# A change to a kernel

A Trainium2 kernel in raw Bass. Each change is traced through the code before it is run; then its result is given, and at the end why.

## The inputs

From the reference program:

~~~python
kernel_name = 'mk_metaformer_d1_conv_nchw2048_r4_c02cf1'
_drawn_inputs = setup_inputs
def setup_inputs(seed: int=0):
    np.random.seed(seed)
    _w = jnp.asarray
    def _rec_inputs():
        import jax
        import jax.numpy as jnp
        _gk = jax.random.key(seed)
        x = -0.0002221 + 1 * jax.random.normal(jax.random.fold_in(_gk, 1), (16, 512, 24, 8), jnp.float32)
        return x
    x = _rec_inputs()
    def _L0_conv_setup():
        import jax, jax.numpy as jnp
        from jax import lax
        import numpy as np
        B, C, H, W = (16, 512, 24, 8)
        CR = C // 8
        key = jax.random.key(seed)
        k1, k2, k3, k4 = jax.random.split(key, 4)
        x = jax.random.normal(k1, (B, C, H, W), dtype=jnp.float32)
        fc1_w = jax.random.normal(k2, (CR, C), dtype=jnp.float32) * (1.0 / np.sqrt(C))
        fc2_w = jax.random.normal(k3, (C, CR), dtype=jnp.float32) * (1.0 / np.sqrt(CR))
        sa_w = jax.random.normal(k4, (1, 2, 7, 7), dtype=jnp.float32) * 0.1
        return {'x': x, 'fc1_w': fc1_w, 'fc2_w': fc2_w, 'sa_w': sa_w}
    _L0_conv_all = _L0_conv_setup()
    _L0_conv_in = {k: v for k, v in _L0_conv_all.items() if k in ('fc1_w', 'fc2_w', 'sa_w')}
    del _L0_conv_all
    def _L0_ffn_setup():
        import jax, jax.numpy as jnp
        import numpy as np
        EPS = 1e-05
        def _bitlinear(x, w):
            rms = jax.lax.rsqrt(jnp.maximum(jnp.mean(w * w), EPS))
            w_quant = jnp.clip(jnp.round(w * rms), -1.0, 1.0) / rms
            w_quant = jax.lax.stop_gradient(w_quant - w) + w
            scale = 127.0 / jnp.maximum(jnp.max(jnp.abs(x), axis=-1, keepdims=True), EPS)
            x_quant = jnp.clip(jnp.round(x * scale), -128.0, 127.0) / scale
            x_quant = jax.lax.stop_gradient(x_quant - x) + x
            return jnp.einsum('bsd,fd->bsf', x_quant, w_quant)
        key = jax.random.key(seed)
        k1, k2, k3 = jax.random.split(key, 3)
        n_embd, d_ff = (512, 2048)
        B, S = (4, 512)
        x = jax.random.normal(k1, (B, S, n_embd), dtype=jnp.float32)
        w1 = jax.random.normal(k2, (d_ff, n_embd), dtype=jnp.float32) * 0.02
        w2 = jax.random.normal(k3, (n_embd, d_ff), dtype=jnp.float32) * 0.02
        return {'x': x, 'w1': w1, 'w2': w2}
    _L0_ffn_all = _L0_ffn_setup()
    _L0_ffn_in = {k: v for k, v in _L0_ffn_all.items() if k in ('w1', 'w2')}
    del _L0_ffn_all
    return {'x': x, 'L0_conv_fc1_w': _L0_conv_in['fc1_w'], 'L0_conv_fc2_w': _L0_conv_in['fc2_w'], 'L0_conv_sa_w': _L0_conv_in['sa_w'], 'L0_ffn_w1': _L0_ffn_in['w1'], 'L0_ffn_w2': _L0_ffn_in['w2']}
def setup_inputs(seed=0):
    import zlib
    import numpy as np
    out = dict(_drawn_inputs(seed))
    spreads = {}
    factors = {}
    for name, (base, spread) in spreads.items():
        noise = np.random.default_rng([zlib.crc32(name.encode()), seed]).standard_normal(out[name].shape)
        drawn = base * np.exp(spread * noise) if base else spread * noise
        out[name] = jnp.asarray(drawn.astype(out[name].dtype))
    for name, factor in factors.items():
        out[name] = (out[name] * factor).astype(out[name].dtype)
    return out
~~~

## The kernel

This version passes the check below. Parts that the changes do not touch are left out, as marked.

~~~python
import concourse.bass as bass
from concourse import mybir
from contextlib import ExitStack
def metaformer_kernel(nc, x, fc1_w, fc2_w, sa_w, w1, w2, out):
    f32, f16, bf16 = mybir.dt.float32, mybir.dt.float16, mybir.dt.bfloat16
    ALU, ACT, AX = mybir.AluOpType, mybir.ActivationFunctionType, mybir.AxisListType
    B, C, H, W = x.shape
    F = w1.shape[0]
    J = fc1_w.shape[0]
    KS = sa_w.shape[2]
    HALO = KS // 2
    P = 128
    IMG = H * W
    TOK = 2 * IMG
    NT = TOK // P
    NC = C // P
    NF = F // P
    FB = F // 512
    NP = B // 2
    ROWS = P // W
    SPLIT = IMG - P
# ... lines 22 to 24 left out
    MAGIC = 1.5 * 2 ** 23 + 0x6600
    x_v = x.rearrange("b (k p) h w -> b p k (h w)", p=P)
    out_v = out.rearrange("b (k p) h w -> b p k (h w)", p=P)
    ctx = ExitStack()
    with ctx:
        def sb(name, shape, dt=f32):
            return ctx.enter_context(nc.sbuf_tensor(name, shape, dt))
        def pb(name, shape, dt=f32):
            return ctx.enter_context(nc.psum_tensor(name, shape, dt))
        def sem(name):
            return ctx.enter_context(nc.semaphore(name))
        w1_room = sb("w1_room", [P, NF * C])
        w1_raw = w1_room[:, :].rearrange("p (k c) -> p k c", c=C)
        w2_raw = sb("w2_raw", [P, NC, F])
        w1T = sb("w1T", [P, NC, F], f16)
        w2T = sb("w2T", [P, NF, C], f16)
# ... lines 41 to 44 left out
        w_sq = sb("w_sq", [P, 2, 4])
        w_sum = sb("w_sum", [P, 2])
        w_ms = sb("w_ms", [P, 2])
        w_rms = sb("w_rms", [P, 2])
        w_unit = sb("w_unit", [P, 2])
        inv_n = sb("inv_n", [P, P])
        half_pow = sb("half_pow", [P, NT])
# ... lines 52 to 54 left out
        TAPS = KS * W
        DIAG0 = P
# ... lines 57 to 65 stand in the diff
        v1 = sb("v1", [P, NT, C])
# ... lines 67 to 73 left out
        out_sb = [w1_room[:, 2 * F + i * NC * TOK:2 * F + (i + 1) * NC * TOK].rearrange("p (k t) -> p k t", k=NC)
# ... lines 75 to 85 stand in the diff
        ca = sb("ca", [P, NC, 2])
        ca_r1 = sb("ca_r1", [P, NC, 2])
# ... lines 88 to 94 stand in the diff
        mv2 = [sb(f"mv2_{i}", [P, 2]) for i in range(2)]
# ... lines 96 to 106 left out
        ps_h = [pb(f"ps_h{i}", [P, 512]) for i in range(2)]
        ps_t = [pb(f"ps_t{i}", [P, 1024], f16) for i in range(2)]
        ps_o = pb("ps_o", [P, 512])
# ... lines 110 to 120 stand in the diff
        w2_loaded = [sem(f"w2_loaded{i}") for i in range(4)]
        fc_loaded = sem("fc_loaded")
        taps_loaded = sem("taps_loaded")
        out_stored = [sem(f"out_stored{i}") for i in range(2)]
# ... lines 125 to 141 stand in the diff
        w_odd_ready = sem("w_odd_ready")
        w_unit_ready = sem("w_unit_ready")
        vector_step = sem("vector_step")
        pool_step = sem("pool_step")
        waits_passed = sem("waits_passed")
        x_turned = sem("x_turned")
        xt_ready = sem("xt_ready")
        stats1_ready = sem("stats1_ready")
        rs1_ready = sem("rs1_ready")
# ... lines 151 to 158 stand in the diff
        ca_tanh_ready = sem("ca_tanh_ready")
# ... lines 160 to 163 left out
        scaled = sem("scaled")
        summed = sem("summed")
        conv_done = sem("conv_done")
        sg_tanh_ready = sem("sg_tanh_ready")
# ... lines 168 to 172 left out
        xq_ready = sem("xq_ready")
# ... lines 174 to 179 left out
        o_done = sem("o_done")
        res_ready = sem("res_ready")
        res_turned = sem("res_turned")
        out_ready = sem("out_ready")
        block = ctx.enter_context(nc.Block())
        class Pair:
            def __init__(self, j, c):
                self.j, self.c, self.par = j, c, c % 2
            def at(self, k, more=0):
                return self.j * (2 * k) + (k * self.c + more)
            def half(self, k, more=0):
                return self.j * k + (k * (self.c // 2) + more)
            def plus(self, d):
                return Pair(self.j, self.c + d)
        class Tile:
            def __init__(self, pair, s):
                self.pair, self.s = pair.plus(s // NT), s % NT
                self.par = (self.pair.par * NT + self.s) % 2
            def at(self, k=1, more=0):
                return self.pair.at(NT * k, self.s * k + more)
# ... lines 200 to 225 stand in the diff
            return ap.bitcast(f16).rearrange("p (c two) -> p c two", two=2)[:, :, 0]
        def tile_cols(s):
            return slice(s * P, (s + 1) * P)
        @block.sync
        def _(sp):
            def load_x(pair, source=None):
                wait(sp, x_turned, pair.at(NT, -NT))
                for i in range(2):
                    src = x_v[pair.at(2, i) if source is None else source * 2 + i]
                    sp.dma_start(x_in[pair.par][:, :, i * IMG:(i + 1) * IMG], src).then_inc(x_loaded[pair.par], 16)
            def store_out(pair):
                wait(sp, out_ready, pair.at(NT, NT))
                for i in range(2):
# ... lines 239 to 245 stand in the diff
                sp.dma_start(w1_raw[:, 4 * i:4 * i + 4, :], w1_v[:, 4 * i:4 * i + 4, :]).then_inc(w1_loaded[i], 16)
            load_x(Pair(0, 1))
            for i in range(4):
                sp.dma_start(w2_raw[:, i, :], w2_v[:, i, :]).then_inc(w2_loaded[i], 16)
# ... lines 250 to 261 left out
            for par in range(2):
                sp.wait_ge(out_stored[par], 32 * NP // 2 + 32)
        @block.gpsimd
        def _(pool):
            made = [0]
# ... lines 267 to 279 stand in the diff
                                   pattern=[[-1, P]], channel_multiplier=1).then_inc(consts_ready, 1)
            pool.affine_select(out=diagonal[:, :], in_=diagonal[:, :], compare_op=ALU.not_equal, fill=1.0,
                               base=-DIAG0, pattern=[[1, DIAG0 + TAPS + P]],
                               channel_multiplier=-1).then_inc(consts_ready, 1)
            pool.affine_select(out=img_pick[:, 0:IMG], in_=img_pick[:, 0:IMG], compare_op=ALU.is_ge, fill=0.0,
# ... lines 285 to 291 stand in the diff
                                   ALU.mult, ALU.add).then_inc(taps_ready, 1)
                pool.tensor_scalar(taps[:, 1, w:w + 1], taps_rev[:, 1, W - 1 - w:W - w], 1.0, 0.0,
                                   ALU.mult, ALU.add).then_inc(taps_ready, 1)
# ... lines 295 to 300 left out
                def link(self, ins):
                    self.done += 1
                    ins.then_inc(pool_step, 1)
                    pool.wait_ge(pool_step, self.j * self.turn + self.done)
# ... lines 305 to 352 left out
            body(Pair(0, 6), False, True)
# ... lines 354 to 374 stand in the diff
                copy(ca_tanh[:, :, :], fc2_ps, ca_tanh_ready, ACT.Tanh, scale=0.5)
            def copy_caT(pair):
                wait(act, ca_turned, pair.at(1, 1))
                wait(act, ca_spread, pair.at(NT))
# ... lines 379 to 391 stand in the diff
                copy(xq[tile.pair.par][:, tile.s, :, :],
                     front16[bank][:, 0:C].rearrange("p (k q) -> p k q", k=NC), xq_ready, bias=-F16_ZERO)
            def gelu(tile):
                wait(act, q1_ready, tile.at(1, 1))
                wait(act, h_turned, tile.at(2, -2))
                for b in range(FB):
                    wait(act, h_done, tile.at(FB, b + 1))
# ... lines 399 to 405 stand in the diff
                         ps_t[i][:, :].rearrange("p (k q) -> p k q", q=P), hq_ready, bias=-F16_ZERO)
            def copy_out(tile, bank):
                wait(act, res_turned, tile.at(1, 1))
# ... lines 409 to 421 stand in the diff
                    copy(weight_dst(k, n), weight_src(k, n), w_even_ready, bias=-F16_ZERO)
            act.wait_ge(fc_turned, 1)
# ... lines 424 to 455 stand in the diff
                    if normalise or s < NT - 2:
                        gelu(Tile(pair, s + 2))
# ... lines 458 to 463 stand in the diff
                    if attend and s == 2:
# ... lines 465 to 481 left out
        def _(dve):
# ... lines 483 to 485 left out
                def link(self, ins):
                    self.done += 1
                    ins.then_inc(vector_step, 1)
                    dve.wait_ge(vector_step, self.j * self.turn + self.done)
# ... lines 490 to 497 left out
            def normalise1(tile):
# ... lines 499 to 505 stand in the diff
                wait(dve, v1_turned, pair.at(NC, k + 1))
                if k == 0:
# ... lines 508 to 516 stand in the diff
                link(dve.tensor_scalar(hid_r[:, :], fc1_ps, 0.0, None, ALU.max))
                dve.tensor_tensor(hid[:, :], hid_r[:, 0:2], hid_r[:, 2:4], ALU.add).then_inc(hid_ready, 1)
            def split_gate(pair):
                wait(dve, ca_tanh_ready, pair.at(1, 1))
                wait(dve, ca_turned, pair.at(1))
                link(dve.tensor_scalar(ca[:, :, :], ca_tanh[:, :, :], 0.5, 0.5, ALU.mult, ALU.add))
                link(dve.tensor_copy(ca_split[:, :, :, 0], ca[:, :, :]))
                link(dve.tensor_tensor(ca_r1[:, :, :], ca[:, :, :], ca_split[:, :, :, 0], ALU.subtract))
                link(dve.tensor_copy(ca_split[:, :, :, 1], ca_r1[:, :, :]))
                dve.tensor_tensor(ca_split[:, :, :, 2], ca_r1[:, :, :], ca_split[:, :, :, 1],
                                  ALU.subtract).then_inc(ca_ready, 1)
# ... lines 528 to 539 stand in the diff
            def add_and_centre(tile):
                par, s = tile.pair.par, tile.s
                t_tile, c = t[par][:, s, :], cen[tile.par]
                wait(dve, scaled, tile.at(1, 1))
# ... lines 544 to 581 left out
            def weight_scale(k):
                dve.wait_ge(squares_done, 4 * k + 4)
                dve.tensor_reduce(w_sum[:, k:k + 1], w_sq[:, k, :], AX.X, ALU.add).then_inc(w_sum_ready, 1)
                dve.wait_ge(ms_ready, k + 1)
                dve.tensor_scalar(w_ms[:, k:k + 1], ms_ps[:, k:k + 1], EPS, None, ALU.max).then_inc(w_ms_ready, 1)
# ... lines 587 to 595 stand in the diff
            def copy_weights(k):
                for n in range(1, 8, 2):
# ... lines 598 to 650 stand in the diff
# ... lines 651 to 658 left out
                    if normalise:
                        add_and_centre(Tile(nxt, s))
# ... lines 661 to 678 stand in the diff
# ... lines 679 to 685 left out
# ... lines 686 to 716 stand in the diff
            def fc2(pair):
                wait(pe, hid_ready, pair.at(1, 1))
                for k in range(NC):
                    last = pe.matmul(fc2_ps[:, k, :], fc2T[:, tile_cols(k)], hid[:, :], start=True, stop=True)
                last.then_inc(fc2_done, 1)
            def turn_ca(pair):
                wait(pe, ca_ready, pair.at(1, 1))
                for k in range(NC):
                    last = pe.transpose(caT_ps[0:6, tile_cols(k)],
                                        ca_split[:, k, :, :].rearrange("p i j -> p (i j)"), idb[:, :])
# ... lines 727 to 753 stand in the diff
                    wait(pe, g_ready, tile.at(FB, b - 1))
                    for k in range(NC):
                        last = pe.matmul(ps_h[b % 2][:, :], xq[tile.pair.par][:, tile.s, k, :],
                                         w1T[:, k, b * 512:(b + 1) * 512], start=(k == 0), stop=(k == NC - 1))
                    last.then_inc(h_done, 1)
# ... lines 759 to 766 left out
            def ffn_out(tile, halves=(0, 1)):
                for i in halves:
# ... lines 769 to 771 left out
                    for k in range(i * NF // 2, (i + 1) * NF // 2):
                        last = pe.matmul(ps_o[:, :], hq[tile.par][:, k, :], w2T[:, k, :],
                                         start=(k == 0), stop=(k == NF - 1))
                    if i == 1:
# ... lines 776 to 794 stand in the diff
                    for m in range(8):
                        c, f = weight_block(k, n, m)
                        src = raw[:, f, tile_cols(c)] if k == 0 else raw[:, c, tile_cols(f)]
# ... lines 798 to 801 left out
            for k in range(NC):
                last = pe.transpose(ps_o[:, k * J:(k + 1) * J], fc1_raw[:, tile_cols(k)], id32[0:J, 0:J])
            last.then_inc(fc_turned, 1)
            for k in range(NC):
# ... lines 806 to 864 stand in the diff
                a = turn_res(Tile(pair, 0), 0, a)
                if attend:
                    b = turn_v1(att, 0, 1, b)
                    a = turn_v1(att, 1, 0, a)
# ... lines 869 to 889 stand in the diff
                if attend:
# ... lines 891 to 916 left out
def kernel(**inputs):
# ... lines 918 to 923 left out
    for name in _INS:
        a = _np.ascontiguousarray(inputs[name])
        arrays[f"in_{name}"] = a
        args.append(nc.dram_tensor(f"in_{name}", a.shape, _mybir.dt.from_np(a.dtype), kind="ExternalInput").ap())
    shape = inputs["x"].shape
    args.append(nc.dram_tensor("out_0", shape, _mybir.dt.float32, kind="ExternalOutput").ap())
# ... lines 930 to 932 left out
~~~

## The check

Each version is built for the chip and then run in the instruction-level simulator with its race detector on. The run must end, and the outputs must be finite and agree with the reference within bounds. A version can fail by a data race, a semaphore race, a deadlock, NaN or inf, wrong values, a read of memory that it has not written, or a refusal by the build. The simulator fills memory that was never written with NaN and refuses most reads of bytes that still belong to an earlier tile.

## Change 1, to the kernel above

~~~diff
--- before.py
+++ after.py
@@ -57,9 +57,9 @@
         diagonal = sb("diagonal", [TAPS, DIAG0 + TAPS + P])
         taps_rev = sb("taps_rev", [TAPS, 2, W])
         taps = sb("taps", [TAPS, 2, W])
-        BLOCKS = [(i, o) for o in range(NT) for i in range(NT) if abs(i - o) <= 1]
-        conv_mat = sb("conv_mat", [P, len(BLOCKS), 2, P])
-        img_mean = sb("img_mean", [P, NT, 2])
+        band = sb("band", [P, 3, 2, 3 * ROWS, W], bf16)
+        band_mid = sb("band_mid", [P, 3, 2, ROWS, W], bf16)
+        band_r1 = sb("band_r1", [P, 2, ROWS + 2 * HALO, W])
         img_pick = sb("img_pick", [6, TOK], bf16)
         x_in = [sb(f"x_in{i}", [P, NC, TOK]) for i in range(2)]
         xt = [sb(f"xt{i}", [P, NT, C]) for i in range(2)]
@@ -75,11 +75,16 @@
                   for i in range(2)]
         junk = sb("junk", [P, F], bf16)
         junk_p = sb("junk_p", [P, C], bf16)
+        junk_m = sb("junk_m", [P, 2, IMG], bf16)
+        magic = sb("magic", [P, 1])
         st1 = sb("st1", [P, NT, 6])
         mv1 = sb("mv1", [P, NT, 2])
         ve1 = sb("ve1", [P, NT])
         rs1 = sb("rs1", [P, NT])
         pooled = sb("pooled", [P, NC, 4])
+        stat_r1 = sb("stat_r1", [P, NT, 2])
+        stat_split = sb("stat_split", [P, NT, 2, 3], bf16)
+        conv_sum = sb("conv_sum", [P, NT])
         hid_r = sb("hid_r", [J, 4])
         hid = sb("hid", [J, 2])
         ca_tanh = sb("ca_tanh", [P, NC, 2])
@@ -88,7 +93,7 @@
         ca_r2 = sb("ca_r2", [P, NC, 2])
         ca_split = sb("ca_split", [P, NC, 2, 3], bf16)
         caT = sb("caT", [6, C], bf16)
-        ch_stat = [sb(f"ch_stat{i}", [P, 2, NT]) for i in range(2)]
+        ch_stat = [sb(f"ch_stat{i}", [P, NT, 2]) for i in range(2)]
         sg_tanh = [sb(f"sg_tanh{i}", [P, NT]) for i in range(2)]
         sg = [sb(f"sg{i}", [P, NT]) for i in range(2)]
         st2 = sb("st2", [P, 6])
@@ -110,11 +115,11 @@
         front = [pb(f"front{i}", [P, 512]) for i in range(2)]
         small = pb("small", [P, 512])
         front16 = [b[:, :].bitcast(f16) for b in front]
-        avg_ps = small[:, 0:2 * NC].rearrange("p (k i) -> p k i", i=2)
         fc1_ps = small[0:J, 16:20]
         fc2_ps = small[:, 32:32 + 2 * NC].rearrange("p (k i) -> p k i", i=2)
-        conv_ps = small[:, 48:48 + NT]
-        ms_ps = small[:, 64:66]
+        conv_ps = small[:, 48:48 + 3 * NT].rearrange("p (o j) -> p o j", j=3)
+        ms_ps = ps_o[:, 4 * P - 2:4 * P]
+        band_ps = ps_h[0][:, 0:(ROWS + 2 * HALO) * 2 * W]
         caT_ps = small[:, 128:128 + C // 2].bitcast(bf16)
         x_loaded = [sem(f"x_loaded{i}") for i in range(2)]
         w1_loaded = [sem(f"w1_loaded{i}") for i in range(4)]
@@ -125,17 +130,18 @@
         consts_ready = sem("consts_ready")
         masks_ready = sem("masks_ready")
         taps_zeroed = sem("taps_zeroed")
-        conv_zeroed = sem("conv_zeroed")
+        band_zeroed = sem("band_zeroed")
         fc_turned = sem("fc_turned")
         fc_ready = sem("fc_ready")
         taps_ready = sem("taps_ready")
-        conv_placed = sem("conv_placed")
-        conv_mat_ready = sem("conv_mat_ready")
+        band_placed = sem("band_placed")
+        band_ready = sem("band_ready")
         squares_done = sem("squares_done")
         w_sum_ready = sem("w_sum_ready")
         ms_ready = sem("ms_ready")
         w_ms_ready = sem("w_ms_ready")
         w_rms_ready = sem("w_rms_ready")
+        w_scaled = sem("w_scaled")
         w_rounded = sem("w_rounded")
         w_turned = sem("w_turned")
         w_even_ready = sem("w_even_ready")
@@ -151,8 +157,9 @@
         normed = sem("normed")
         v1_turned = sem("v1_turned")
         max_ready = sem("max_ready")
-        avg_done = sem("avg_done")
-        pooled_ready = sem("pooled_ready")
+        mean_ready = sem("mean_ready")
+        stat_ready = sem("stat_ready")
+        conv_sum_ready = sem("conv_sum_ready")
         fc1_done = sem("fc1_done")
         hid_ready = sem("hid_ready")
         fc2_done = sem("fc2_done")
@@ -200,26 +207,22 @@
         def wait(eng, semaphore, value):
             if not isinstance(value, int) or value > 0:
                 eng.wait_ge(semaphore, value)
-        CONV_PARTS = [((0, 0), (0, ROWS), 0, 0), ((2, 2), (2 * ROWS, 3 * ROWS), 0, ROWS * 2 * W),
-                      ((1, 1), (ROWS, 2 * ROWS), 1, 0)]
-        for n, (i, o) in enumerate([(0, 1), (1, 0), (1, 2), (2, 1)]):
-            first_row = o * ROWS if i < o else (o + 1) * ROWS - HALO
-            CONV_PARTS.append(((i, o), (first_row, first_row + HALO), 1, (ROWS + n * HALO) * 2 * W))
-        def conv_cuts(i, o, rows):
-            if (i, o) == (1, 1):
-                return [(rows[0], H, slice(0, SPLIT)), (H, rows[1], slice(SPLIT, P))]
-            return [(rows[0], rows[1], slice(0, P))]
         def weight_block(k, n, m):
-            return (n // 2, n % 2 * 8 + m) if k == 0 else (m % NC, 2 * n + m // NC)
+            return (m // 2, 2 * n + m % 2) if k == 0 else (n // 2, n % 2 * 8 + m)
         def weight_dst(k, n):
             if k == 0:
-                return w1T[:, n // 2, n % 2 * 1024:(n % 2 + 1) * 1024]
-            return w2T[:, 2 * n:2 * n + 2, :].rearrange("p a c -> p (a c)")
+                return w1T[:, :, 2 * n * P:(2 * n + 2) * P]
+            return w2T[:, n % 2 * 8:(n % 2 + 1) * 8, tile_cols(n // 2)]
         def weight_src(k, n):
-            return ps_t[n % 2][:, :]
+            return ps_t[n % 2][:, :].rearrange("p (a b) -> p a b", b=2 * P if k == 0 else P)
+        def quarter(k, raw, i):
+            return raw[:, 4 * i:4 * i + 4, :] if k == 0 else raw[:, i, :]
         XQ_BANK = [1, 1, 0]
         OUT_BANK = 0
-        TURN = 2 * (NT * (7 + 3 + 1) + 6)
+        TURN = 2 * (NT * (7 + 3 + 1) + 9)
+        def wait_all(eng, pairs):
+            for semaphore, value in pairs:
+                wait(eng, semaphore, value)
         def steady(eng):
             eng.sem_inc(waits_passed, 1)
         def low_halves(ap):
@@ -239,7 +242,13 @@
                     sp.dma_start(out_v[pair.at(2, i)], out_sb[pair.par][:, :, i * IMG:(i + 1) * IMG]).then_inc(out_stored[pair.par], 16)
             for par in range(2):
                 sp.sem_inc(out_stored[par], 32)
-            load_x(Pair(0, 0))
+            sp.wait_ge(taps_zeroed, 1)
+            for wi in range(W):
+                first = max(0, wi + HALO - (W - 1))
+                last = min(KS - 1, wi + HALO)
+                slot = (W - 1) - (wi + HALO - first)
+                sp.dma_start(taps_rev[wi:TAPS:W, :, slot:slot + last - first + 1],
+                             sa_w[0, :, :, first:last + 1].rearrange("c d k -> d c k")).then_inc(taps_loaded, 16)
             w1_v = w1.rearrange("(k p) c -> p k c", p=P)
             w2_v = w2.rearrange("(k p) f -> p k f", p=P)
             for i in range(4):
@@ -267,13 +276,12 @@
             def step(ins):
                 made[0] += 1
                 ins.then_inc(pool_step, 1)
+            pool.memset(taps_rev[:, :, :], 0.0).then_inc(taps_zeroed, 1)
             for m in (id32, id16, idb):
                 step(pool.memset(m[:, :], 0.0))
             step(pool.memset(diagonal[:, :], 0.0))
             step(pool.memset(img_pick[:, :], 1.0))
-            pool.memset(half_pow[:, :], -0.5).then_inc(pool_step, 1)
-            made[0] += 1
-            pool.memset(taps_rev[:, :, :], 0.0).then_inc(taps_zeroed, 1)
+            step(pool.memset(half_pow[:, :], -0.5))
             pool.wait_ge(pool_step, made[0])
             for m in (id32, id16, idb):
                 pool.affine_select(out=m[:, :], in_=m[:, :], compare_op=ALU.not_equal, fill=1.0, base=0,
@@ -285,7 +293,8 @@
                                base=2, pattern=[[0, IMG]], channel_multiplier=-1).then_inc(consts_ready, 1)
             pool.affine_select(out=img_pick[:, IMG:TOK], in_=img_pick[:, IMG:TOK], compare_op=ALU.is_ge, fill=0.0,
                                base=-3, pattern=[[0, IMG]], channel_multiplier=1).then_inc(consts_ready, 1)
-            pool.memset(conv_mat[:, :, :, :], 0.0).then_inc(conv_zeroed, 1)
+            pool.memset(band[:, :, :, :, :], 0.0).then_inc(band_zeroed, 1)
+            pool.memset(band_mid[:, :, :, :, :], 0.0).then_inc(band_zeroed, 1)
             pool.wait_ge(taps_loaded, 16 * W)
             for w in range(W):
                 pool.tensor_scalar(taps[:, 0, w:w + 1], taps_rev[:, 0, W - 1 - w:W - w], 1.0 / C, 0.0,
@@ -354,21 +363,24 @@
             body(Pair(0, 7), False, False)
         @block.scalar
         def _(act):
+            for i in range(2):
+                act.dma_start(x_in[0][:, :, i * IMG:(i + 1) * IMG], x_v[i]).then_inc(x_loaded[0], 16)
             act.dma_start(fc1_raw[:, :], fc1_w).then_inc(fc_loaded, 16)
             act.dma_start(fc2_raw[:, :, :], fc2_w.rearrange("(k p) j -> p k j", p=P)).then_inc(fc_loaded, 16)
-            act.wait_ge(taps_zeroed, 1)
-            for wi in range(W):
-                first = max(0, wi + HALO - (W - 1))
-                last = min(KS - 1, wi + HALO)
-                slot = (W - 1) - (wi + HALO - first)
-                act.dma_start(taps_rev[wi:TAPS:W, :, slot:slot + last - first + 1],
-                              sa_w[0, :, :, first:last + 1].rearrange("c d k -> d c k")).then_inc(taps_loaded, 16)
             def copy(out_ap, in_ap, signal, func=ACT.Copy, **more):
                 act.activation(out_ap, in_ap, func, **more).then_inc(signal, 1)
             def copy_x(tile, bank):
                 wait(act, x_turned, tile.at(1, 1))
                 wait(act, q1_ready, tile.at(1, 1 - 2 * NT))
                 copy(xt[tile.pair.par][:, tile.s, :], front[bank][:, :], xt_ready)
+            def token_mean(pair, k, bank):
+                wait(act, max_ready, pair.at(NC, k + 1))
+                if k == 0:
+                    wait(act, fc1_done, pair.at(1))
+                for i in range(2):
+                    wait(act, mean_ready, pair.at(2 * NC, 2 * k + i - 1))
+                    copy(junk_m[:, i, :], front[bank][:, i * IMG:(i + 1) * IMG], mean_ready, scale=1.0 / IMG,
+                         accum_out=pooled[:, k, 2 + i:3 + i])
             def gate_channels(pair):
                 wait(act, fc2_done, pair.at(1, 1))
                 wait(act, ca_ready, pair.at(1))
@@ -379,13 +391,13 @@
                 copy(caT[:, :], caT_ps[0:6, :], caT_ready)
             def sum_channels(tile):
                 wait(act, scaled, tile.at(1, 1))
-                wait(act, conv_done, tile.pair.at(1, -1))
+                wait(act, stat_ready, tile.pair.at(1, -1))
                 wait(act, summed, tile.at())
                 copy(junk_p[:, :], pv[tile.pair.par][:, tile.s, :], summed,
-                     accum_out=ch_stat[tile.pair.par][:, 0, tile.s:tile.s + 1])
+                     accum_out=ch_stat[tile.pair.par][:, tile.s, 0:1])
             def gate_tokens(pair):
-                wait(act, conv_done, pair.at(1, 1))
-                copy(sg_tanh[pair.par][:, :], conv_ps, sg_tanh_ready, ACT.Tanh, scale=0.5)
+                wait(act, conv_sum_ready, pair.at(1, 1))
+                copy(sg_tanh[pair.par][:, :], conv_sum[:, :], sg_tanh_ready, ACT.Tanh, scale=0.5)
             def copy_xq(tile, bank):
                 wait(act, xq_turned, tile.at(1, 1))
                 wait(act, h_done, tile.at(FB, FB - NT * FB))
@@ -399,7 +411,6 @@
                     copy(g[tile.par][:, b * 512:(b + 1) * 512], ps_h[b % 2][:, :], g_ready, ACT.Gelu,
                          scale=s1[tile.pair.par][:, tile.s:tile.s + 1])
             def copy_hq(tile):
-                wait(act, o_done, tile.at(1, -1))
                 for i in range(2):
                     wait(act, h_turned, tile.at(2, i + 1))
                     copy(hq[tile.par][:, i * NF // 2:(i + 1) * NF // 2, :],
@@ -409,13 +420,17 @@
                 wait(act, out_stored[tile.pair.par], tile.pair.half(32, 32))
                 copy(out_sb[tile.pair.par][:, :, tile_cols(tile.s)],
                      front[bank][:, :].rearrange("p (k q) -> p k q", k=NC), out_ready)
-            def squares(k, raw, loaded):
-                for i in range(4):
+            def squares(k, raw, loaded, quarters):
+                for i in quarters:
                     act.wait_ge(loaded[i], 16)
                     wait(act, squares_done, 4 * k + i)
-                    src = raw[:, 4 * i:4 * i + 4, :] if k == 0 else raw[:, i, :]
                     dst = junk[:, :].rearrange("p (a b) -> p a b", b=C) if k == 0 else junk[:, :]
-                    copy(dst, src, squares_done, ACT.Square, accum_out=w_sq[:, k, i:i + 1])
+                    copy(dst, quarter(k, raw, i), squares_done, ACT.Square, accum_out=w_sq[:, k, i:i + 1])
+            def scale_weights(k, raw):
+                act.wait_ge(w_rms_ready, k + 1)
+                for i in (1, 3):
+                    copy(quarter(k, raw, i), quarter(k, raw, i), w_scaled, ACT.Identity, scale=w_rms[:, k:k + 1],
+                         bias=magic[:, 0:1])
             def copy_weights(k):
                 for n in range(0, 8, 2):
                     act.wait_ge(w_turned, 8 * k + n + 1)
@@ -424,32 +439,42 @@
             copy(fc1T[:, :, :], ps_o[:, 0:NC * J].rearrange("p (k j) -> p k j", k=NC), fc_ready)
             act.wait_ge(fc_turned, 2)
             copy(fc2T[:, :], front[0][0:J, :], fc_ready)
-            pair0, pair1 = Pair(0, 0), Pair(0, 1)
+            pair0, pair1, pair2 = Pair(0, 0), Pair(0, 1), Pair(0, 2)
             for s in range(NT):
                 copy_x(Tile(pair0, s), s % 2)
+            for k in range(NC):
+                token_mean(pair0, k, k % 2)
             gate_channels(pair0)
             copy_caT(pair0)
+            squares(0, w1_raw, w1_loaded, (0, 1))
             for s in range(NT):
                 sum_channels(Tile(pair0, s))
-            squares(0, w1_raw, w1_loaded)
+            squares(0, w1_raw, w1_loaded, (2, 3))
             gate_tokens(pair0)
+            act.wait_ge(masks_ready, 2)
+            scale_weights(0, w1_raw)
             copy_weights(0)
-            for s in range(NT):
-                copy_xq(Tile(pair0, s), s % 2)
+            copy_xq(Tile(pair0, 0), 0)
+            squares(1, w2_raw, w2_loaded, (0, 1))
             gelu(Tile(pair0, 0))
-            squares(1, w2_raw, w2_loaded)
-            for s in range(NT):
-                copy_x(Tile(pair1, s), s % 2)
+            copy_xq(Tile(pair0, 1), 1)
+            copy_xq(Tile(pair0, 2), 0)
+            squares(1, w2_raw, w2_loaded, (2, 3))
+            for s in range(NT):
+                copy_x(Tile(pair1, s), (s + 1) % 2)
+            gelu(Tile(pair0, 1))
+            scale_weights(1, w2_raw)
             copy_weights(1)
             copy_hq(Tile(pair0, 0))
-            gelu(Tile(pair0, 1))
+            for k in range(NC):
+                token_mean(pair1, k, k % 2)
             gate_channels(pair1)
             copy_caT(pair1)
             for s in range(NT):
                 sum_channels(Tile(pair1, s))
+            for s in range(NT):
+                copy_x(Tile(pair2, s), (s + 1) % 2)
             gate_tokens(pair1)
-            for s in range(NT):
-                copy_x(Tile(Pair(0, 2), s), (s + 1) % 2)
             def body(pair, attend, normalise):
                 nxt, att, fresh = pair.plus(1), pair.plus(2), pair.plus(3)
                 for s in range(NT):
@@ -458,6 +483,9 @@
                     copy_out(Tile(pair, s), OUT_BANK)
                     if normalise or s < NT - 1:
                         copy_hq(Tile(pair, s + 1))
+                    if attend and s == 0:
+                        for k in range(NC):
+                            token_mean(att, k, (k + 1) % 2)
                     if attend and s == 1:
                         gate_channels(att)
                         copy_caT(att)
@@ -499,7 +527,7 @@
                 if tile.s == 0:
                     wait(dve, stats1_ready, tile.pair.at(NT, NT))
                     wait(dve, rs1_ready, tile.pair.at(1, 1))
-                    wait(dve, avg_done, tile.pair.at(1))
+                    wait(dve, v1_turned, tile.pair.at(NC))
                 dve.tensor_scalar(v1[:, tile.s, :], xt[tile.pair.par][:, tile.s, :], mv1[:, tile.s, 0:1],
                                   rs1[:, tile.s:tile.s + 1], ALU.subtract, ALU.mult).then_inc(normed, 1)
             def token_max(pair, k, bank):
@@ -508,9 +536,6 @@
                     wait(dve, fc1_done, pair.at(1))
                 dve.tensor_reduce(pooled[:, k, 0:2], front[bank][:, 0:TOK].rearrange("p (i t) -> p i t", i=2),
                                   AX.X, ALU.max).then_inc(max_ready, 1)
-            def token_mean(pair):
-                wait(dve, avg_done, pair.at(1, 1))
-                dve.tensor_copy(pooled[:, :, 2:4], avg_ps).then_inc(pooled_ready, 1)
             def hidden(pair):
                 wait(dve, fc1_done, pair.at(1, 1))
                 wait(dve, fc2_done, pair.at(1))
@@ -528,12 +553,25 @@
             def scale_channels(tile, bank):
                 wait(dve, ca_spread, tile.at(1, 1))
                 wait(dve, normed, tile.at(1, 1))
-                wait(dve, conv_done, tile.pair.at(1, -1))
                 steady(dve)
                 dve.tensor_tensor_reduce(out=pv[tile.pair.par][:, tile.s, :], in0=v1[:, tile.s, :],
                                          in1=front[bank][:, :], scale=1.0, scalar=-3.0e38, op0=ALU.mult,
-                                         op1=ALU.max, accum_out=ch_stat[tile.pair.par][:, 1, tile.s:tile.s + 1]
+                                         op1=ALU.max, accum_out=ch_stat[tile.pair.par][:, tile.s, 1:2]
                                          ).then_inc(scaled, 1)
+            def split_stats(pair):
+                wait(dve, summed, pair.at(NT, NT))
+                wait(dve, scaled, pair.at(NT, NT))
+                wait(dve, conv_done, pair.at(1))
+                st = ch_stat[pair.par][:, :, :]
+                link(dve.tensor_copy(stat_split[:, :, :, 0], st))
+                link(dve.tensor_tensor(stat_r1[:, :, :], st, stat_split[:, :, :, 0], ALU.subtract))
+                link(dve.tensor_copy(stat_split[:, :, :, 1], stat_r1[:, :, :]))
+                dve.tensor_tensor(stat_split[:, :, :, 2], stat_r1[:, :, :], stat_split[:, :, :, 1],
+                                  ALU.subtract).then_inc(stat_ready, 1)
+            def sum_conv(pair):
+                wait(dve, conv_done, pair.at(1, 1))
+                wait(dve, sg_tanh_ready, pair.at(1))
+                dve.tensor_reduce(conv_sum[:, :], conv_ps, AX.X, ALU.add).then_inc(conv_sum_ready, 1)
             def token_gate(pair):
                 wait(dve, sg_tanh_ready, pair.at(1, 1))
                 link(dve.tensor_scalar(sg[pair.par][:, :], sg_tanh[pair.par][:, :], 0.5, 0.5, ALU.mult, ALU.add))
@@ -587,9 +625,12 @@
                 dve.wait_ge(w_rms_ready, k + 1)
             def round_weights(k, raw):
                 for i in range(4):
-                    part = raw[:, 4 * i:4 * i + 4, :] if k == 0 else raw[:, i, :]
-                    link(dve.tensor_scalar(part, part, w_rms[:, k:k + 1], -1.0, ALU.mult, ALU.max))
-                    dve.tensor_scalar(part, part, 1.0, MAGIC, ALU.min, ALU.add).then_inc(w_rounded, 1)
+                    part = quarter(k, raw, i)
+                    if i % 2:
+                        dve.wait_ge(w_scaled, 2 * k + i // 2 + 1)
+                    else:
+                        link(dve.tensor_scalar(part, part, w_rms[:, k:k + 1], MAGIC, ALU.mult, ALU.add))
+                    dve.tensor_scalar(part, part, MAGIC - 1, MAGIC + 1, ALU.max, ALU.min).then_inc(w_rounded, 1)
                 link(dve.reciprocal(w_unit[:, k:k + 1], w_rms[:, k:k + 1]))
                 dve.tensor_scalar(w_unit[:, k:k + 1], w_unit[:, k:k + 1], 1.0 / 127.0, None,
                                   ALU.mult).then_inc(w_unit_ready, 1)
@@ -598,53 +639,60 @@
                     dve.wait_ge(w_turned, 8 * k + n + 1)
                     dve.tensor_scalar(weight_dst(k, n), weight_src(k, n), -F16_ZERO, None,
                                       ALU.add).then_inc(w_odd_ready, 1)
-            link(dve.memset(img_mean[:, :, :], 0.0))
             dve.memset(inv_n[:, :], 1.0 / (F * C)).then_inc(masks_ready, 1)
-            dve.memset(img_mean[:, 0, 0:1], 1.0 / IMG).then_inc(masks_ready, 1)
-            dve.memset(img_mean[0:SPLIT, 1, 0:1], 1.0 / IMG).then_inc(masks_ready, 1)
-            dve.memset(img_mean[SPLIT:P, 1, 1:2], 1.0 / IMG).then_inc(masks_ready, 1)
-            dve.memset(img_mean[:, 2, 1:2], 1.0 / IMG).then_inc(masks_ready, 1)
-            dve.wait_ge(conv_zeroed, 1)
-            dve.wait_ge(conv_placed, 1)
-            for (i, o), rows, bank, col in CONV_PARTS:
-                for lo, hi, parts in conv_cuts(i, o, rows):
-                    n = hi - lo
-                    src = ps_h[bank][parts, col + (lo - rows[0]) * 2 * W:col + (hi - rows[0]) * 2 * W]
-                    dst = conv_mat[parts, BLOCKS.index((i, o)), :, (lo - o * ROWS) * W:(hi - o * ROWS) * W]
-                    for ch in range(2):
-                        dve.tensor_copy(dst[:, ch, :].rearrange("p (r w) -> p r w", w=W),
-                                        src.rearrange("p (r c w) -> p r c w", c=2, w=W)[:, :, ch, :]
-                                        ).then_inc(conv_mat_ready, 1)
+            dve.memset(magic[:, :], MAGIC).then_inc(masks_ready, 1)
+            def make_bands():
+                dve.wait_ge(band_zeroed, 2)
+                dve.wait_ge(band_placed, 1)
+                src = band_ps.rearrange("p (r c w) -> p c r w", c=2, w=W)
+                first = ROWS - HALO
+                part = [band[:, j, :, first:first + ROWS + 2 * HALO, :] for j in range(3)]
+                for ch in range(2):
+                    link(dve.tensor_copy(part[0][:, ch], src[:, ch]))
+                    link(dve.tensor_tensor(band_r1[:, ch], src[:, ch], part[0][:, ch], ALU.subtract))
+                    link(dve.tensor_copy(part[1][:, ch], band_r1[:, ch]))
+                    link(dve.tensor_tensor(part[2][:, ch], band_r1[:, ch], part[1][:, ch], ALU.subtract))
+                for lo, hi, parts in ((0, H - ROWS, slice(0, SPLIT)), (H - ROWS, ROWS, slice(SPLIT, P))):
+                    for j in range(3):
+                        dve.tensor_copy(band_mid[parts, j, :, lo:hi, :],
+                                        band[parts, j, :, ROWS + lo:ROWS + hi, :]).then_inc(band_ready, 1)
             pair0, pair1, pair2 = Pair(0, 0), Pair(0, 1), Pair(0, 2)
             def attend_all(pair):
-                for s in range(NT):
-                    normalise1(Tile(pair, s))
                 for k in range(NC):
                     token_max(pair, k, k % 2)
-                token_mean(pair)
                 hidden(pair)
                 split_gate(pair)
                 for s in range(NT):
                     scale_channels(Tile(pair, s), s % 2)
             for s in range(NT):
                 stats1(Tile(pair0, s))
+            for s in range(NT):
+                normalise1(Tile(pair0, s))
+            make_bands()
             attend_all(pair0)
+            split_stats(pair0)
+            sum_conv(pair0)
             weight_scale(0)
             round_weights(0, w1_raw)
+            token_gate(pair0)
+            add_and_centre(Tile(pair0, 0))
             copy_weights(0)
-            token_gate(pair0)
-            for s in range(NT):
-                add_and_centre(Tile(pair0, s))
+            add_and_centre(Tile(pair0, 1))
+            add_and_centre(Tile(pair0, 2))
             weight_scale(1)
             round_weights(1, w2_raw)
             for s in range(NT):
                 stats1(Tile(pair1, s))
+            hidden_scale(Tile(pair0, 0))
             copy_weights(1)
-            hidden_scale(Tile(pair0, 0))
+            for s in range(NT):
+                normalise1(Tile(pair1, s))
+            hidden_scale(Tile(pair0, 1))
             attend_all(pair1)
-            hidden_scale(Tile(pair0, 1))
             for s in range(NT):
                 stats1(Tile(pair2, s))
+            split_stats(pair1)
+            sum_conv(pair1)
             def body(pair, attend, normalise):
                 nxt, att, fresh = pair.plus(1), pair.plus(2), pair.plus(3)
                 for s in range(NT):
@@ -661,18 +709,19 @@
                     if attend and s == 0:
                         for k in range(NC):
                             token_max(att, k, (k + 1) % 2)
-                        token_mean(att)
+                    if attend and s == 1:
                         hidden(att)
-                    if attend and s == 1:
-                        split_gate(att)
                     if normalise or s < NT - 2:
                         hidden_scale(Tile(pair, s + 2))
                     if attend and s == 1:
+                        split_gate(att)
                         scale_channels(Tile(att, 0), 0)
                         scale_channels(Tile(att, 1), 1)
                     if attend and s == 2:
+                        split_stats(att)
                         for k in range(NT):
                             stats1(Tile(fresh, k))
+                        sum_conv(att)
             entry = chain.done
             with dve.Fori(0, 3) as j:
                 chain.j, chain.turn = j, TURN
@@ -686,31 +735,23 @@
         def _(pe):
             def turn_x(tile, bank, freed):
                 wait(pe, x_loaded[tile.pair.par], tile.pair.half(32, 32))
-                wait(pe, *freed)
+                wait_all(pe, freed)
                 for k in range(NC):
                     last = pe.transpose(front[bank][:, tile_cols(k)], x_in[tile.pair.par][:, k, tile_cols(tile.s)],
                                         id32[:, :])
                 last.then_inc(x_turned, 1)
-                return xt_ready, tile.at(1, 1)
+                return [(xt_ready, tile.at(1, 1))]
             def turn_v1(pair, k, bank, freed):
                 wait(pe, normed, pair.at(NT, NT))
-                wait(pe, *freed)
+                wait_all(pe, freed)
                 for s in range(NT):
                     last = pe.transpose(front[bank][:, tile_cols(s)], v1[:, s, tile_cols(k)], id32[:, :])
                 last.then_inc(v1_turned, 1)
-                return max_ready, pair.at(NC, k + 1)
-            def average(pair):
-                wait(pe, sg_tanh_ready, pair.at(1))
-                if pair.c == 1 and isinstance(pair.j, int):
-                    pe.wait_ge(w_ms_ready, 2)
-                for k in range(NC):
-                    for s in range(NT):
-                        last = pe.matmul(avg_ps[:, k, :], v1[:, s, tile_cols(k)], img_mean[:, s, :],
-                                         start=(s == 0), stop=(s == NT - 1))
-                last.then_inc(avg_done, 1)
+                return [(mean_ready, pair.at(2 * NC, 2 * k + 2))]
             def fc1(pair):
-                wait(pe, pooled_ready, pair.at(1, 1))
                 wait(pe, max_ready, pair.at(NC, NC))
+                wait(pe, mean_ready, pair.at(2 * NC, 2 * NC))
+                wait(pe, conv_sum_ready, pair.at(1))
                 for k in range(NC):
                     last = pe.matmul(fc1_ps, fc1T[:, k, :], pooled[:, k, :], start=(k == 0), stop=(k == NC - 1))
                 last.then_inc(fc1_done, 1)
@@ -727,27 +768,29 @@
                 last.then_inc(ca_turned, 1)
             def spread_ca(tile, bank, freed):
                 wait(pe, caT_ready, tile.pair.at(1, 1))
-                wait(pe, *freed)
+                wait_all(pe, freed)
                 pe.matmul(front[bank][:, :], img_pick[:, tile_cols(tile.s)], caT[:, :], start=True,
                           stop=True).then_inc(ca_spread, 1)
-                return scaled, tile.at(1, 1)
+                return [(scaled, tile.at(1, 1))]
             def conv(pair):
-                wait(pe, summed, pair.at(NT, NT))
-                wait(pe, scaled, pair.at(NT, NT))
+                wait(pe, stat_ready, pair.at(1, 1))
                 for o in range(NT):
-                    terms = [(i, ch) for i in range(NT) if (i, o) in BLOCKS for ch in range(2)]
-                    for n, (i, ch) in enumerate(terms):
-                        last = pe.matmul(conv_ps[:, o:o + 1], conv_mat[:, BLOCKS.index((i, o)), ch, :],
-                                         ch_stat[pair.par][:, ch, i:i + 1], start=(n == 0), stop=(n == len(terms) - 1))
+                    near = [i for i in range(NT) if abs(i - o) <= 1]
+                    terms = [(i, ch, j) for i in near for ch in range(2) for j in range(3)]
+                    for n, (i, ch, j) in enumerate(terms):
+                        rows = ROWS * (o - i + 1)
+                        mat = band_mid[:, j, ch] if i == o == 1 else band[:, j, ch, rows:rows + ROWS]
+                        last = pe.matmul(conv_ps[:, o, :], mat.rearrange("p r w -> p (r w)"), stat_split[:, i, ch, :],
+                                         start=(n == 0), stop=(n == len(terms) - 1))
                 last.then_inc(conv_done, 1)
             def turn_xq(tile, bank, freed):
                 wait(pe, cen_rounded, tile.at(1, 1))
-                wait(pe, *freed)
+                wait_all(pe, freed)
                 q = low_halves(cen[tile.par][:, :])
                 for k in range(NC):
                     last = pe.transpose(front16[bank][:, tile_cols(k)], q[:, tile_cols(k)], id16[:, :])
                 last.then_inc(xq_turned, 1)
-                return xq_ready, tile.at(1, 1)
+                return [(xq_ready, tile.at(1, 1))]
             def ffn_in(tile):
                 wait(pe, xq_ready, tile.at(1, 1))
                 for b in range(FB):
@@ -776,19 +819,20 @@
                         last.then_inc(o_done, 1)
             def turn_res(tile, bank, freed):
                 wait(pe, res_ready, tile.at(1, 1))
-                wait(pe, *freed)
+                wait_all(pe, freed)
                 for k in range(NC):
                     last = pe.transpose(front[bank][:, tile_cols(k)], res[tile.par][:, tile_cols(k)], id32[:, :])
                 last.then_inc(res_turned, 1)
-                return out_ready, tile.at(1, 1)
+                return [(out_ready, tile.at(1, 1))]
             def weight_mean(k):
                 pe.wait_ge(w_sum_ready, k + 1)
-                pe.wait_ge(sg_tanh_ready, 1)
+                pe.wait_ge(masks_ready, 1)
+                pe.wait_ge(fc_ready, 2)
                 wait(pe, w_ms_ready, k)
                 pe.matmul(ms_ps[:, k:k + 1], inv_n[:, :], w_sum[:, k:k + 1], start=True, stop=True).then_inc(ms_ready, 1)
             def turn_weights(k, raw):
-                pe.wait_ge(w_rounded, 4 * k + 4)
                 for n in range(8):
+                    pe.wait_ge(w_rounded, 4 * k + n // 2 + 1)
                     if n >= 2 or k:
                         done = 4 * k + n // 2
                         pe.wait_ge(w_odd_ready if n % 2 else w_even_ready, done)
@@ -806,59 +850,54 @@
                 last = pe.transpose(front[0][0:J, tile_cols(k)], fc2_raw[:, k, :], id32[:, :])
             last.then_inc(fc_turned, 1)
             pe.wait_ge(taps_ready, 2 * W)
-            for (i, o), rows, bank, col in CONV_PARTS:
-                for r in range(*rows):
-                    start = DIAG0 - (W * (r - HALO) - P * i)
-                    last = pe.matmul(ps_h[bank][:, col + (r - rows[0]) * 2 * W:col + (r - rows[0] + 1) * 2 * W],
-                                     diagonal[:, start:start + P], taps[:, :, :].rearrange("k c w -> k (c w)"),
-                                     start=True, stop=True)
-            last.then_inc(conv_placed, 1)
+            for n, r in enumerate(range(-HALO, ROWS + HALO)):
+                start = DIAG0 - W * (r - HALO)
+                last = pe.matmul(band_ps[:, n * 2 * W:(n + 1) * 2 * W], diagonal[:, start:start + P],
+                                 taps[:, :, :].rearrange("k c w -> k (c w)"), start=True, stop=True)
+            last.then_inc(band_placed, 1)
             pair0, pair1, pair2 = Pair(0, 0), Pair(0, 1), Pair(0, 2)
             def attend_all(pair, a, b):
                 banks = [a, b]
                 for k in range(NC):
                     banks[k % 2] = turn_v1(pair, k, k % 2, banks[k % 2])
-                average(pair)
                 fc1(pair)
                 fc2(pair)
                 turn_ca(pair)
                 for s in range(NT):
                     banks[s % 2] = spread_ca(Tile(pair, s), s % 2, banks[s % 2])
                 return banks
-            a = turn_x(Tile(pair0, 0), 0, (fc_ready, 2))
-            b = turn_x(Tile(pair0, 1), 1, (fc_ready, 2))
+            a = turn_x(Tile(pair0, 0), 0, [(fc_ready, 2)])
+            b = turn_x(Tile(pair0, 1), 1, [])
             a = turn_x(Tile(pair0, 2), 0, a)
-            pe.wait_ge(masks_ready, 5)
             a, b = attend_all(pair0, a, b)
-            conv_parts = sum(2 * len(conv_cuts(i, o, rows)) for (i, o), rows, _, _ in CONV_PARTS)
-            pe.wait_ge(conv_mat_ready, conv_parts)
+            weight_mean(0)
+            pe.wait_ge(band_ready, 6)
             conv(pair0)
-            weight_mean(0)
             turn_weights(0, w1_raw)
             a = turn_xq(Tile(pair0, 0), 0, a)
-            b = turn_xq(Tile(pair0, 1), 1, b)
-            a = turn_xq(Tile(pair0, 2), 0, a)
             pe.wait_ge(w_even_ready, 4)
             pe.wait_ge(w_odd_ready, 4)
             ffn_in(Tile(pair0, 0))
+            b = turn_xq(Tile(pair0, 1), 1, b)
+            a = turn_xq(Tile(pair0, 2), 0, a)
             weight_mean(1)
-            a = turn_x(Tile(pair1, 0), 0, a)
-            b = turn_x(Tile(pair1, 1), 1, b)
-            a = turn_x(Tile(pair1, 2), 0, a)
+            b = turn_x(Tile(pair1, 0), 1, b)
+            a = turn_x(Tile(pair1, 1), 0, a)
+            b = turn_x(Tile(pair1, 2), 1, b)
+            ffn_in(Tile(pair0, 1))
             turn_weights(1, w2_raw)
             pe.wait_ge(w_even_ready, 8)
             pe.wait_ge(w_odd_ready, 8)
             turn_hq(Tile(pair0, 0))
-            ffn_in(Tile(pair0, 1))
             a, b = attend_all(pair1, a, b)
             ffn_out(Tile(pair0, 0))
-            conv(pair1)
             b = turn_x(Tile(pair2, 0), 1, b)
             a = turn_x(Tile(pair2, 1), 0, a)
             b = turn_x(Tile(pair2, 2), 1, b)
+            conv(pair1)
             def body(pair, attend, normalise):
                 nxt, att, fresh = pair.plus(1), pair.plus(2), pair.plus(3)
-                a = b = (xq_ready, pair.at(NT, NT))
+                a = b = [(xq_ready, pair.at(NT, NT))]
                 if attend or normalise:
                     wait(pe, xt_ready, att.at(NT, NT))
                 ffn_in(Tile(pair, 2))
@@ -869,21 +908,21 @@
                 turn_hq(Tile(pair, 1))
                 if attend:
                     b = turn_v1(att, 2, 1, b)
+                ffn_out(Tile(pair, 1), (0,))
+                if attend:
                     a = turn_v1(att, 3, 0, a)
-                    average(att)
-                ffn_out(Tile(pair, 1), (0,))
                 if normalise:
                     b = turn_xq(Tile(nxt, 0), 1, b)
                 ffn_out(Tile(pair, 1), (1,))
-                if attend:
-                    fc1(att)
                 if normalise:
                     ffn_in(Tile(pair, 3))
                 a = turn_res(Tile(pair, 1), 0, a)
                 if attend:
-                    fc2(att)
+                    fc1(att)
                 turn_hq(Tile(pair, 2))
                 ffn_out(Tile(pair, 2), (0,))
+                if attend:
+                    fc2(att)
                 if normalise:
                     b = turn_xq(Tile(nxt, 1), 1, b)
                 ffn_out(Tile(pair, 2), (1,))
~~~

### Trace

1. Hunks in diff order.
- Buffers: `conv_mat` and `img_mean` go; `band`, `band_mid` (bf16), `band_r1`, `junk_m`, `magic`, `stat_r1`, `stat_split`, `conv_sum` come. `ch_stat` becomes [P, NT, 2].
- PSUM: `avg_ps` goes. `conv_ps` becomes small[48:57], `ms_ps` moves to ps_o[510:512], and `band_ps` is ps_h[0][0:352].
- Semaphores: `band_zeroed`, `band_placed`, `band_ready`, `w_scaled`, `mean_ready`, `stat_ready` and `conv_sum_ready` replace the conv_mat and average ones.
- Helpers: `weight_block`, `weight_dst` and `weight_src` are reordered, `quarter` and `wait_all` added, `TURN` uses 9 in place of 6.
- sync and scalar swap the tap loads and the pair 0 load. gpsimd zeroes `taps_rev` first, then the bands.
- scalar: `token_mean`, `scale_weights`, split `squares`, new preamble order.
- vector: `split_stats`, `sum_conv`, `make_bands`, new rounding, new preamble order.
- tensor: lists of waits, banded `conv`, `average` removed, `weight_mean` moved ahead of `conv(pair0)`.

2. Sizes: H=24, W=8, P=128, ROWS=16, HALO=3, IMG=192, TOK=384, NT=3, NC=4, NF=16, SPLIT=64, TAPS=56. SBUF gains 4608+1536+1408+768+4+24+36+12 = 8396 bytes per partition and loses 7168+24 = 7192. The growth is 1204 bytes before padding; the total cannot be formed because allocations are left out.

3. Do the bands index correctly? `range(-HALO, ROWS + HALO)` gives 22 rows, 352 columns, inside one 512-column bank. For r=-3, `start` is 128+48=176, and 176+128=304 fits 312. For r=7 it is 96. For r=18 it is 8. `band` is filled at rows 13 to 34 of 48. In `conv`, `rows = ROWS * (o - i + 1)` gives 0, 16 or 32, so every slice stays inside 48. The image boundary lies at partition 64 of tile 1; `band_mid` keeps rows 0–7 for partitions 0–63 and rows 8–15 for 64–127. Six copies match `pe.wait_ge(band_ready, 6)`. The zeros come from the two memsets behind `dve.wait_ge(band_zeroed, 2)`. The indices close.

4. Do the conv groups disturb one another in `small`? The PSUM page of the Trainium skill says a first matmul clears accumulate bits over its bank and quadrants but not data. Each `o` group finishes before the next starts on the same queue, and `fc1` is likewise contiguous, so earlier results survive.

5. Weight blocks. For k=0, n=3, m=5: c=2, f=7. The source view has b=256, so column 5*128 is a=2, second half, and the destination is w1T[:, 2, 896:1024], which is f=7. That needs quarter 7//4=1, and the wait is n//2+1=2 rounded quarters. For k=1, n=7: c=3, f=8+m, quarter 3, wait 4+3+1=8. Both agree.

6. Rounding. Quarters 1 and 3 go through `scale_weights` with `bias=magic[:, 0:1]`. `magic` is written by a DVE memset counted in `masks_ready`, and `act.wait_ge(masks_ready, 2)` precedes the first read. For k=1, `w_scaled` values 3 and 4 are awaited for i=1 and 3, matching four increments in all. Clipping to MAGIC±1 after the add leaves low halves 0x65FF, 0x6600 and 0x6601, the three wanted codes.

7. Pair 0 load on the scalar queue. Two DMAs raise `x_loaded[0]` to 32. A later `load_x` into that buffer has `wait(sp, x_turned, pair.at(NT, -NT))`, which is 3 for pair 2, so those increments come after the first wait has been met.

8. Token mean. For n=2k+i the wait is n-1 and the buffer is `junk_m[:, i]`, last written by n-2, so the reuse is ordered. `max_ready` puts this read after the DVE read of the same bank. The next transpose waits for `mean_ready` 2k+2. For pair 0: k=2 waits 2 and k=3 waits 4; the first two `spread_ca` calls wait 6 and 8. These close.

9. Links per pair rise by the three in `split_stats`, matching 6 becoming 9, as far as the printed lines show.

10. Preamble order, tensor queue: `attend_all(pair0, a, b)`, then `weight_mean(0)`, then `pe.wait_ge(band_ready, 6)`, then `conv(pair0)`. The order of the last call against `weight_mean(0)` is new. Question: what must arrive before `weight_mean(0)` passes? Its first line is `pe.wait_ge(w_sum_ready, k + 1)`, that is `w_sum_ready` at 1.

11. The producer is in `weight_scale`: `dve.tensor_reduce(w_sum[:, k:k + 1], ...).then_inc(w_sum_ready, 1)`. The first call is `weight_scale(0)`. On the vector queue the new order is `attend_all(pair0)`, `split_stats(pair0)`, `sum_conv(pair0)`, `weight_scale(0)`. No earlier printed call of `weight_scale` exists, and the semaphore has no other printed increment.

12. Can the vector engine reach `weight_scale(0)`? `split_stats(pair0)` needs `summed` 3 and `scaled` 3. ACT reaches the sums after `squares(0, w1_raw, w1_loaded, (0, 1))`, which only needs loads, and the three `spread_ca` matmuls sit before `weight_mean(0)`. So `split_stats` completes and `stat_ready` becomes 1. Next is `sum_conv(pair0)`, whose first line is `wait(dve, conv_done, pair.at(1, 1))`: the value is 1*0+1 = 1, positive, so a real wait is issued.

13. `conv_done` is raised only by `last.then_inc(conv_done, 1)` at the end of `conv`. The first call, `conv(pair0)`, stands behind `weight_mean(0)` on the tensor queue. So the tensor queue waits for `w_sum_ready` 1, held behind the vector queue's wait for `conv_done` 1, held behind the tensor queue.

14. Could either queue step past its wait? The tensor engine page of the Trainium skill limits reordering to pulling LDWEIGHTS ahead of in-flight matmuls, with matmuls kept in program order; the DVE is strict FIFO. A `wait_ge` in the stream is therefore not passed. The old order had no such loop: `conv(pair0)` preceded `weight_mean(0)`, and DVE had no wait for `conv_done` 1 ahead of `weight_scale(0)`, since `scale_channels` waited for `tile.pair.at(1, -1)`, which is -1 and emits nothing.

15. Does ACT break the loop? It finishes `squares` (2, 3) and then stops at `gate_tokens(pair0)` for `conv_sum_ready` 1, which comes from the same `sum_conv`. It becomes a third party in the stall and supplies neither missing increment.

16. Remaining places. `ms_ps` in ps_o is ordered after the fc copies by `pe.wait_ge(fc_ready, 2)`. `normalise1` waits `v1_turned` at NC times the pair, which replaces `avg_done` as the release of `v1`. Neither shows a fault.

17. Weighing: the loop in steps 10 to 14 is made of fixed queue orders and does not depend on timing. Nothing found earlier in the preamble would end the run first. The forecast is a deadlock, with PE in `weight_mean(0)`, DVE in `sum_conv(pair0)` and ACT in `gate_tokens(pair0)`.

Verdict before the run: it deadlocks (chance of passing: 3 in 100).

### Result

The version deadlocked.

~~~text
DeadlockException: Deadlock detected!
simulate(): machine quiescent with 19 timeline(s) still parked — deadlock:
  core 0 I-1189: parked on SemWait { wait: SyncWait { sync_type: semaphore, id: 157, ant_name: Some("conv_done"), wait_mode: sem_ge_imm, wait_value: Some(1), wait_reg: None }, receive_overhead_ns: 7 }
  core 0 I-220: parked on SemWait { wait: SyncWait { sync_type: semaphore, id: 126, ant_name: Some("w_ms_ready"), wait_mode: sem_ge_imm, wait_value: Some(1), wait_reg: None }, receive_overhead_ns: 35 }
  core 0 I-2313: parked on SemWait { wait: SyncWait { sync_type: semaphore, id: 124, ant_name: Some("w_sum_ready"), wait_mode: sem_ge_imm, wait_value: Some(1), wait_reg: None }, receive_overhead_ns: 12 }
[cut]
~~~

## Trying a fix

Steps 10 to 14 found it: I-2313 is PE's `w_sum_ready` 1 and I-1189 DVE's `conv_done` 1. I-220, at `w_ms_ready` 1, is likely Pool downstream; the list is cut. Moving `weight_scale(0)` before `sum_conv(pair0)` keeps the new tensor order.

~~~diff
--- before.py
+++ after.py
@@ -672,6 +672,6 @@
             attend_all(pair0)
             split_stats(pair0)
+            weight_scale(0)
             sum_conv(pair0)
-            weight_scale(0)
             round_weights(0, w1_raw)
             token_gate(pair0)
~~~

ACT finishes all four `squares` before `gate_tokens(pair0)`, so `w_sum_ready` reaches 1 without `conv_done`. PE then runs `weight_mean(0)` and `conv(pair0)`, and `sum_conv(pair0)` still precedes `round_weights(0)`, whose `w_scaled` wait needs `gate_tokens`. No count or space changes. The end of `weight_scale` and later stages hidden by the stall remain the risk. Chance of passing: 87 in 100.

The patched version passed the check.

The run confirms that the patch cures the fault in the simulator (the patched version was not run on a chip). It leaves the new tensor order whole, but `sum_conv(pair0)`, and with it `gate_tokens(pair0)`, now stands behind the waits of `weight_scale(0)`. By the code, `weight_mean(0)` after `conv(pair0)` would also break the loop, untested and at the cost of that order. Placing I-220 on Pool was a guess at left-out lines, marked likely.

## Why change 1 failed

The rule that decides the case: each queue meets its waits in program order, so two waits whose only missing increments each stand behind the other wait can never be met. It comes from the code together with the tensor engine page of the Trainium skill: DVE is FIFO, and PE only pulls weight loads ahead. Before the change, `conv(pair0)` came ahead of `weight_mean(0)`. A chip would hang likewise (not run).

The trace in hindsight. Steps 10 to 14 decided it, and they hold. Recounted: 22 rows of 16 columns give 352; growth 8396 less 7168+24 gives 1204; TURN's 9 is 6 plus three links; six band copies. Step 15's claim that ACT stalls in `gate_tokens(pair0)` fits the code, but the shown part of the message does not name it. Steps 2 and 9 rested partly on left-out lines. The patched version's pass settles for the simulator the doubts on space, link counts, bands and the mean handshake. Step 16 named no second fault, and the run showed none.

To carry over. When a change reorders or adds waits or increments on any queue, list for each wait where its increments stand and which waits stand ahead of them, and look for a ring of two or more queues in which each missing increment stands behind a wait that only the next queue can meet.
